# A change to a kernel

A Trainium2 kernel in raw Bass. Each change is traced through the code before it is run; then its result is given, and at the end why.

## The inputs

The reference program's inputs, by name, type and shape:

~~~text
L0_attn_x: float32 [16, 512, 128]
L0_attn_Wq: float32 [128, 128]
L0_attn_bq: float32 [128]
L0_attn_Wk: float32 [128, 128]
L0_attn_bk: float32 [128]
L0_attn_Wv: float32 [128, 128]
L0_attn_bv: float32 [128]
L0_attn_Wo: float32 [128, 128]
L0_attn_norm_w: float32 [8]
L0_ffn_in_proj_w: float32 [384, 128]
L0_ffn_in_proj_b: float32 [384]
L0_ffn_out_proj_w: float32 [128, 128]
L0_ffn_out_proj_b: float32 [128]
L0_ffn_ln1_g: float32 [128]
L0_ffn_ln1_b: float32 [128]
L0_ffn_ln2_g: float32 [128]
L0_ffn_ln2_b: float32 [128]
L0_ffn_wg: float32 [128, 8]
L0_ffn_w1: float32 [8, 128, 512]
L0_ffn_b1: float32 [8, 512]
L0_ffn_w2: float32 [8, 512, 128]
L0_ffn_b2: float32 [8, 128]
~~~

## The kernel

This version passes the check below. Parts that the changes do not touch are left out, as marked.

~~~python
from contextlib import ExitStack
import numpy as np
import concourse.bass as bass
from concourse import mybir
ALU = mybir.AluOpType
ACT = mybir.ActivationFunctionType
F32 = mybir.dt.float32
BF16 = mybir.dt.bfloat16
AX = mybir.AxisListType.X
P = 128
D = 128
LB, NS = 16, 512
TT = 4
# ... lines 14 to 19 stand in the diff
E, FF = 8, 512
CAP = LB * NS // E
LN_EPS = 1e-5
RMS_EPS = float(np.finfo(np.float32).eps)
NEG = -1e30
class Batch:
    def __init__(self, i, off):
        self.i, self.off = i, off
    def next(self, n=1):
        return Batch(self.i, self.off + n)
    def prev(self):
        return Batch(self.i, self.off - 1)
    @property
    def number(self):
        return self.i * 2 + self.off
    @property
    def parity(self):
        return self.off % 2
class Signal:
    def __init__(self, sem, per):
        self.sem, self.per = sem, per
    def by(self, b, n=None):
        const = b.off * self.per + (self.per if n is None else n) + 1
        if isinstance(b.i, int):
            return max(b.i * 2 * self.per + const, 1)
        assert const >= 1, "a wait below one"
        return b.i * (2 * self.per) + const
class Phase:
    pass
def start(eng, signals):
    for sig in signals:
        eng.sem_inc(sig.sem, 1)
# ... lines 52 to 58 stand in the diff
    parts, loads = {}, []
    for pack, rows in PACKS.items():
        size = sum(int(np.prod(shape)) for _, shape in rows)
        whole = sb("pack_" + pack, [P, size])
        src = t["pack_" + pack]
        loads.append((whole[:], src.rearrange("(a n) -> a n", a=1).broadcast_to([P, size]) if pack == "wide" else src))
        at = 0
        for name, shape in rows:
            n = int(np.prod(shape))
# ... lines 68 to 75 left out
def build(nc, t):
    ctx = ExitStack()
    with ctx:
        def sb(name, shape, dt=F32):
            return ctx.enter_context(nc.sbuf_tensor(name, shape, dt))
        def sem(name):
            return ctx.enter_context(nc.semaphore(name))
        bank = [ctx.enter_context(nc.psum_tensor(f"bank{i}", [P, 512], F32)) for i in range(8)]
        loaded, loads = packs(sb, t)
        ident = loaded["ident"]
        wqkvT = loaded["wqkvT"]
        woT = loaded["woT"]
# ... lines 88 to 91 left out
        wg = loaded["wg"]
        bqkv = loaded["bqkv"]
        bcol = loaded["bcol"]
        pbcol = sb("pbcol", [P, 1])
        ln = loaded["ln"]
        nw = loaded["norm_w"]
        trig = loaded["trig"]
        b1T = loaded["b1T"]
# ... lines 100 to 105 stand in the diff
        first = loaded["first"]
        mhalf = sb("mhalf", [P, TT])
        lneps = sb("lneps", [P, TT])
        b2m = sb("b2m", [TT * E, D + TT])
# ... lines 110 to 114 left out
            everything["sb"] = lambda name, shape, dt=F32: early.enter_context(nc.sbuf_tensor(name, shape, dt))
            everything["sem"] = lambda name: lasting.enter_context(nc.semaphore(name))
            soft = softmax_attention(nc, t, bank, everything)
            prep = preparation(nc, t, bank, everything)
        everything["sb"] = lambda name, shape, dt=F32: lasting.enter_context(nc.sbuf_tensor(name, shape, dt))
        squared = squared_attention_and_experts(nc, t, bank, everything)
        program(nc, lasting.enter_context(nc.Block()), prep, soft, squared)
def program(nc, block, prep, soft, squared):
    Turn, TURNS, AHEAD, LAST = squared.Turn, squared.TURNS, squared.AHEAD, squared.LAST
    two = range(2)
    b0 = Batch(0, 0)
    IN_LOOP = (NB - 4) // 2
    after_loop = [Batch(0, o) for o in range(2 * IN_LOOP + 1, NB + 1)]
    LASTB = NB // 2 - 1
    def T(name):
        return Turn(b0, AHEAD, name)
    @block.sync
    def _(sp):
        soft.load(Batch(0, 0))
        soft.load(Batch(0, 1))
        start(sp, [*soft.signals, *squared.signals])
        for o in range(2, 6):
            soft.load(Batch(0, o))
        with sp.Fori(0, NB // 2 - 3) as i:
            for o in two:
                soft.load(Batch(i, o + 6))
                soft.store(Batch(i, o))
        for o in two:
# ... lines 143 to 156 stand in the diff
    @block.tensor
    def _(pe):
        prep.first_in(pe)
        soft.zeros_in(pe)
# ... lines 161 to 176 left out
        for c in range(TT):
            squared.pe_qkv(b0, c, T(f"qkv'{c}"))
        soft.pe_step(s15)
        soft.pe_step(s16)
        prep.tables_in(pe)
        squared.pe_turn_qk(b0, 0, T("q'"))
        squared.pe_turn_qk(b0, 1, T("k'"))
        squared.pe_y1T(b0, T("y1T'"))
# ... lines 185 to 190 stand in the diff
                squared.pe_body(Batch(i, o), TURNS)
        squared.pe_body(Batch(LASTB, 1), LAST)
    @block.scalar
    def _(act):
# ... lines 195 to 204 left out
        s13, s14, s15, s16 = after_loop
        soft.act_step(s13)
        squared.act_xT(b0, T("xT'"))
        soft.act_step(s14)
# ... lines 209 to 219 stand in the diff
        squared.act_body(b0, TURNS)
        with act.Fori(0, LASTB) as i:
            for o in (1, 2):
                squared.act_body(Batch(i, o), TURNS)
        squared.act_body(Batch(LASTB, 1), LAST)
    @block.gpsimd
    def _(pool):
        zero = pool.to_reg(0.0)
# ... lines 228 to 249 left out
        squared.pool_body(b0, zero, before=False)
# ... lines 251 to 254 left out
        squared.pool_body(last_b, zero, more=False)
# ... lines 256 to 258 left out
    def _(dve):
# ... lines 260 to 276 left out
        squared.dve_xn(b0)
        soft.dve_step(s14)
        for c in range(TT):
            squared.dve_qkv(b0, c, T(f"qkv'{c}"))
        soft.dve_step(s15)
        squared.dve_ms(b0)
        prep.tables_in(dve)
        squared.dve_qn(b0)
        squared.dve_swap(b0)
# ... lines 286 to 291 stand in the diff
        squared.dve_res(b0)
        soft.memory_free(dve)
        squared.dve_body(b0, TURNS, before=False)
        with dve.Fori(0, LASTB) as i:
            for o in (1, 2):
                squared.dve_body(Batch(i, o), TURNS)
        last_b = Batch(LASTB, 1)
        squared.dve_body(last_b, LAST)
        squared.dve_ln2(last_b, Turn(last_b, LAST, "bias"))
# ... lines 301 to 303 left out
def preparation(nc, t, bank, m):
    opT, mexp, cpad, rope, nw, b2m, trig, b1T = (m[k] for k in ("opT", "mexp", "cpad", "rope", "nw", "b2m", "trig", "b1T"))
    pe, act, pool, dve = nc.tensor, nc.scalar, nc.gpsimd, nc.vector
    FC = FF // P
    sb, sem = m["sb"], m["sem"]
# ... lines 309 to 312 left out
    B_PB, B_C, B_M = bank[5], bank[5], bank[6:8]
    first_loaded, rest_loaded, experts_loaded = sem("first_loaded"), sem("rest_loaded"), sem("experts_loaded")
    b1pad_zeroed, rope_ready, b1pad_ready, pb_full, pb_ready = (
        sem(n) for n in ("b1pad_zeroed", "rope_ready", "b1pad_ready", "pb_full", "pb_ready"))
    m_full, m_read, c_full, c_ready, cpad_ready = (
        sem(n) for n in ("m_full", "m_read", "c_full", "c_ready", "cpad_ready"))
    early, *rest = m["loads"]
    rest += [(m["upper"][:], t["c_upper"]), (b2m[:], t["b2m"])]
    def act_loads():
        act.dma_start(*early).then_inc(first_loaded, 16)
        for to, src in rest:
            act.dma_start(to, src).then_inc(rest_loaded, 16)
# ... lines 325 to 327 left out
    def first_in(eng):
        eng.wait_ge(first_loaded, 16)
    def rest_in(eng):
        eng.wait_ge(rest_loaded, 16 * len(rest))
# ... lines 332 to 343 left out
    def pe_experts():
        for e in range(E):
# ... lines 346 to 349 left out
            for c in range(FC):
                last = nc.tensor.matmul(B_M[e % 2][:, 0:D], w1T[:, e, c, :], w2[:, e, c, :],
# ... lines 352 to 355 left out
        for e in range(E):
            for c in range(FC):
                last = nc.tensor.matmul(B_C[0:TT * E, 0:D], b1pad[:, e, c, :], w2[:, e, c, :],
# ... lines 359 to 385 left out
    phase = Phase()
    phase.act_loads = act_loads
    phase.first_in = first_in
    phase.rest_in = rest_in
    phase.pool_fill = pool_fill
    phase.pe_column = pe_column
    phase.dve_column = dve_column
    phase.pe_experts = pe_experts
    phase.dve_zero = dve_zero
    phase.dve_tables = dve_tables
    phase.dve_experts = dve_experts
    phase.tables_in = tables_in
    return phase
def softmax_attention(nc, t, bank, m):
# ... lines 400 to 402 left out
    sb, sem = m["sb"], m["sem"]
    sp, pe, act, pool, dve = nc.sync, nc.tensor, nc.scalar, nc.gpsimd, nc.vector
    def sig(name, per=1):
        return Signal(sem(name), per)
    two = range(2)
    xs = [sb(f"xs{i}", [P, TT, D]) for i in two]
    stats = sb("stats", [P, TT, 6])
    mv = sb("mv", [P, TT, 2])
    rstd = sb("rstd", [P, TT])
    mr = sb("mr", [P, TT])
    nb = sb("nb", [P, TT])
    xn = sb("xn", [P, TT, D])
    xT = [sb(f"xT{i}", [P, TT * P]) for i in two]
# ... lines 416 to 440 left out
    s = {n: sig("a_" + n, per) for n, per in dict(
        stats=TT, mv=TT, veps=1, rstd=1, mr=1, nb=1, xn=TT, xT_full=1, xT=1, xb=1, q_full=1, q=1, k_full=1, k=HB, v_full=1, v=1,
# ... lines 443 to 446 left out
    B_XT, B_Q, B_K, B_V, B_S, B_O, B_Y = *bank[0:6], bank[6:8]
# ... lines 448 to 451 left out
            sp.wait_ge(s["xn"].sem, s["xn"].by(b.next(-2)))
# ... lines 453 to 459 left out
    def turn_x(b):
        pe.wait_ge(s["xn"].sem, s["xn"].by(b))
        pe.wait_ge(s["xT"].sem, s["xT"].by(b.prev()))
        for c in range(TT):
            last = nc.tensor.transpose(B_XT[:, c * P:(c + 1) * P], xn[:, c, :], ident[:])
        last.then_inc(s["xT_full"].sem, 1)
    def project_qk(b):
        pe.wait_ge(s["xT"].sem, s["xT"].by(b))
# ... lines 468 to 471 left out
    def project_v(b):
        pe.wait_ge(s["v"].sem, s["v"].by(b.prev()))
        for c in range(TT):
            last = nc.tensor.matmul(B_V[:, c * D:(c + 1) * D], xT[b.parity][:, c * P:(c + 1) * P],
                                    ipT[:, 2 * D:3 * D], start=True, stop=True)
        last.then_inc(s["v_full"].sem, 1)
    def scores(b):
# ... lines 479 to 481 left out
        for c in range(TT):
            for k in range(4):
                a = c * P + 32 * k
                last = nc.tensor.matmul(B_S[32 * k:32 * k + 32, c * P:(c + 1) * P], qT[:, a:a + 32],
                                        kTm[:, :, a:a + 32], start=True, stop=True)
        last.then_inc(s["sc_full"].sem, 1)
    def values(b):
# ... lines 489 to 491 left out
        for c in range(TT):
            for h in range(HB):
                last = nc.tensor.matmul(B_O[32 * h:32 * h + 32, c * P:(c + 1) * P], v[b.parity][:, c, 32 * h:32 * h + 32],
                                        pT[:, c * HB + h, :], start=True, stop=True)
        last.then_inc(s["o_full"].sem, 1)
    def output(b):
# ... lines 498 to 500 left out
        for c in range(TT):
            nc.tensor.matmul(B_Y[b.parity][:, c * D:(c + 1) * D], oT[:, c * P:(c + 1) * P], opT[:], start=True, stop=False)
            last = nc.tensor.matmul(B_Y[b.parity][:, c * D:(c + 1) * D], xb[b.parity][:, c * P:(c + 1) * P], ident[:],
# ... lines 504 to 522 left out
        nc.scalar.activation(xT[b.parity][:], B_XT[:], ACT.Copy).then_inc(s["xT"].sem, 1)
# ... lines 524 to 548 left out
                                 scale=rstd[:, c:c + 1]).then_inc(s["xn"].sem, 1)
# ... lines 550 to 571 left out
        pool.wait_ge(s["mv"].sem, s["mv"].by(b))
        pool.wait_ge(s["xn"].sem, s["xn"].by(b.prev()))
        nc.gpsimd.tensor_tensor(rstd[:], mv[:, :, 1], lneps[:], ALU.add).then_inc(s["veps"].sem, 1)
        pool.wait_ge(s["veps"].sem, s["veps"].by(b))
        nc.gpsimd.tensor_tensor(rstd[:], rstd[:], mhalf[:], ALU.pow).then_inc(s["rstd"].sem, 1)
        pool.wait_ge(s["rstd"].sem, s["rstd"].by(b))
# ... lines 578 to 624 left out
            nc.vector.bn_stats(stats[:, c, :], xs[b.parity][:, c, :]).then_inc(s["stats"].sem, 1)
        dve.wait_ge(s["stats"].sem, s["stats"].by(b))
        dve.sem_inc(alone, 1)
        for c in range(TT):
            nc.vector.bn_aggr(mv[:, c, :], stats[:, c, :]).then_inc(s["mv"].sem, 1)
    def copy_xb(b):
        dve.wait_ge(s["xT"].sem, s["xT"].by(b))
# ... lines 632 to 677 left out
    def k_bank_free(eng):
        eng.wait_ge(s["k"].sem, s["k"].by(Batch(0, NB - 1)))
    def v_s_banks_free(eng):
        eng.wait_ge(s["v"].sem, s["v"].by(Batch(0, NB - 1)))
        eng.wait_ge(s["sc"].sem, s["sc"].by(Batch(0, NB - 1)))
    def banks_free(eng):
        eng.wait_ge(s["yn"].sem, s["yn"].by(Batch(0, NB - 1)))
    def memory_free(eng):
        eng.wait_ge(s["y1"].sem, s["y1"].by(Batch(0, NB - 1)))
        for o in two:
            eng.wait_ge(stored[o].sem, 16 * (NB // 2) + 1)
    phase = Phase()
    phase.signals = [*s.values(), zeroed, *stored]
    phase.load = load
    phase.store = store
    phase.all_stored = all_stored
    phase.pe_step = pe_step
    phase.act_step = act_step
    phase.pool_step = pool_step
    phase.dve_step = dve_step
    phase.pool_zero = pool_zero
    phase.zeros_in = zeros_in
    phase.banks_free = banks_free
    phase.k_bank_free = k_bank_free
    phase.v_s_banks_free = v_s_banks_free
    phase.memory_free = memory_free
    return phase
# ... lines 705 to 710 stand in the diff
    W = OFF * DA
    sb, sem = m["sb"], m["sem"]
    sp, pe, act, pool, dve = nc.sync, nc.tensor, nc.scalar, nc.gpsimd, nc.vector
    two = range(2)
    pat = [sb(f"pat{i}", [P, HA, P]) for i in two]
    fk = [sb(f"fk{i}", [P, HA, OFF, DA]) for i in two]
    fq = [sb(f"fq{i}", [P, HA, OFF, DA]) for i in two]
    fqT = [sb(f"fqT{i}", [P, FB, P]) for i in two]
    state = [sb(f"state{i}", [P, FB, D]) for i in two]
    y1 = [sb(f"b_y1_{i}", [P, TT, D]) for i in two]
# ... lines 721 to 725 left out
    outs = [sb(f"outs{i}", [P, TT, D]) for i in two]
    sq = sb("sq", [P, TT, H2, DA])
    qn = sb("qn", [P, TT, H2, DA])
    t1 = sb("t1", [P, TT, H2, DA])
    t2 = sb("t2", [P, TT, H2, DA])
    qr = sb("qr", [P, TT, 2 * D])
    qT = sb("b_qT", [P, TT * P])
# ... lines 733 to 738 stand in the diff
    xn = sb("b_xn", [P, TT, D])
    res = [sb(f"res{i}", [P, TT, D]) for i in two]
    xT = sb("b_xT", [P, TT * P])
    qkv = [sb(f"qkv{i}", [P, TT, 3 * D]) for i in two]
    ms, lnv, r0, va, ra, rb, rc, rr = (sb(n, [P, TT, H2]) for n in ("ms", "lnv", "r0", "va", "ra", "rb", "rc", "rr"))
    zT = sb("zT", [P, TT * P])
    lg = sb("lg", [P, TT, E])
# ... lines 746 to 756 left out
    w = [sb(f"w{i}", [P, TT, E]) for i in two]
    wT = sb("wT", [TT * E, P])
    stats2, mv2, rstd2 = sb("stats2", [P, TT, 6]), sb("mv2", [P, TT, 2]), sb("rstd2", [P, TT])
    S_BANKS, G_BANKS, ST_A, ST_B, B_Z = bank[0:2], bank[2:5], bank[5], bank[6], bank[7]
    x_loaded = [sem(f"b_x_loaded{i}") for i in two]
    y_loaded = [sem(f"b_y_loaded{i}") for i in two]
# ... lines 763 to 778 stand in the diff
    MOVED = {"xT'": ("xT", 1, 1), "q'": ("qT", 1, 1), "k'": ("kg", GA, 1), "y1T'": ("y1T", 1, 1), "lg'": ("lg", 1, 1),
             "rank'": ("carry", 1, 1), "wT": ("wT", 1, 0), "bias": ("ym", 1, 0), "out": ("zo", 1, 0)}
    MOVED.update({f"qkv'{c}": ("qkv", c + 1, 1) for c in range(TT)})
    MOVED.update({f"fq{c}{h}": ("fqT", 2 * c - 1 + (h == "b"), 0) for c in range(1, TT) for h in "ab"})
# ... lines 783 to 794 left out
            signal, n, ahead = MOVED[before]
            self.prior = s[signal]
            self.moved = self.prior.by(of.next() if ahead else of, n)
    xv = x.rearrange("b (c p) d -> b p c d", p=P)
# ... lines 799 to 804 stand in the diff
        sp.dma_start(xs[b.parity][:], xv[b.number]).then_inc(x_loaded[b.parity], 16)
    def load_y1(b):
        if not (isinstance(b.i, int) and b.number < 2):
            sp.wait_ge(s["acc"].sem, s["acc"].by(b.prev().prev(), TT * E - E + 1))
        sp.dma_start(y1[b.parity][:], yv[b.number]).then_inc(y_loaded[b.parity], 16)
    def store(b):
        sp.wait_ge(s["outs"].sem, s["outs"].by(b))
        sp.dma_start(ov[b.number], outs[b.parity][:]).then_inc(stored[b.parity].sem, 16)
    def all_stored():
        for o in two:
            sp.wait_ge(stored[o].sem, 16 * (NB // 2) + 1)
    def pe_xT(b, turn):
        pe.wait_ge(s["xn"].sem, s["xn"].by(b))
        pe.wait_ge(turn.prior.sem, turn.moved)
        to = turn.to
        for c in range(TT):
            last = nc.tensor.transpose(to[:, c * P:(c + 1) * P], xn[:, c, :], ident[:])
        last.then_inc(passed, 1)
    def pe_qkv(b, c, turn):
        pe.wait_ge(s["xT"].sem, s["xT"].by(b))
        pe.wait_ge(turn.prior.sem, turn.moved)
        to = turn.to
        nc.tensor.matmul(to[:, 0:3 * D], xT[:, c * P:(c + 1) * P], wqkvT[:], start=True, stop=True).then_inc(passed, 1)
    def pe_turn_qk(b, which, turn):
        pe.wait_ge(s["qr"].sem, s["qr"].by(b))
        pe.wait_ge(turn.prior.sem, turn.moved)
        to = turn.to
# ... lines 832 to 848 stand in the diff
        for k in range(FB):
            turn = turns[k // 4]
            if k % 4 == 0:
                pe.wait_ge(turn.prior.sem, turn.moved)
                to = turn.to
            last = nc.tensor.transpose(to[:, k % 4 * P:(k % 4 + 1) * P], fq[(c + 1) % 2][:].rearrange("p h o i -> p (h o i)")[:, k * P:(k + 1) * P], ident[:])
            if k in (3, FB - 1):
                last.then_inc(passed, 1)
    def pe_state(b, c):
# ... lines 858 to 862 left out
        for k in range(FB):
            to = ST_A[:, k * P:(k + 1) * P] if k < 4 else ST_B[:, 0:P]
            last = nc.tensor.matmul(to, fk[c % 2][:].rearrange("p h o i -> p (h o i)")[:, k * P:(k + 1) * P],
                                    qkv[b.parity][:, c, 2 * D:3 * D], start=(c == 0 and k in (0, 4)), stop=(c == TT - 2),
                                    skip_group_check=True)
        last.then_inc(s["st_full"].sem, 1)
    def pe_values(b, c):
        if c == 0:
            pe.wait_ge(s["z"].sem, s["z"].by(b.prev()))
        else:
            pe.wait_ge(s["z"].sem, s["z"].by(b, c))
            pe.wait_ge(s["fqT"].sem, s["fqT"].by(b, 2 * c))
            pe.wait_ge(s["state"].sem, s["state"].by(b, 2 * c))
            for k in range(FB):
                nc.tensor.matmul(B_Z[:, 0:P], state[(c - 1) % 2][:, k, :], fqT[(c + 1) % 2][:, k, :], start=(k == 0), stop=False,
                                 skip_group_check=True)
        pe.wait_ge(s["vm"].sem, s["vm"].by(b))
        pe.wait_ge(s["masked"].sem, s["masked"].by(b, GA * (c + 1)))
        for j in range(GA):
            for g in range(GA):
                last = nc.tensor.matmul(B_Z[32 * g:32 * g + 32, 0:P], vm[b.parity][:, c, g * GA + j, :],
                                        pat[c % 2][:, g * GA + j, :], start=(c == 0 and j == 0), stop=(j == GA - 1),
                                        skip_group_check=True)
        last.then_inc(s["z_full"].sem, 1)
    def pe_out(b, turn):
        pe.wait_ge(s["z"].sem, s["z"].by(b))
        pe.wait_ge(turn.prior.sem, turn.moved)
        to = turn.to
        for c in range(TT):
            last = nc.tensor.matmul(to[:, c * D:(c + 1) * D], zT[:, c * P:(c + 1) * P], woT[:], start=True, stop=True)
        last.then_inc(passed, 1)
    def pe_y1T(b, turn):
        pe.wait_ge(y_loaded[b.parity], b.i * 16 + 16 * (b.off // 2 + 1))
        pe.wait_ge(turn.prior.sem, turn.moved)
        to = turn.to
        for c in range(TT):
            last = nc.tensor.transpose(to[:, c * P:(c + 1) * P], y1[b.parity][:, c, :], ident[:])
        last.then_inc(passed, 1)
    def pe_logits(b, turn):
        pe.wait_ge(s["y1T"].sem, s["y1T"].by(b))
        pe.wait_ge(turn.prior.sem, turn.moved)
        to = turn.to
        for c in range(TT):
            last = nc.tensor.matmul(to[:, c * E:(c + 1) * E], y1T[b.parity][:, c * P:(c + 1) * P], wg[:], start=True, stop=True)
        last.then_inc(passed, 1)
    def pe_rank(b, turn):
        pe.wait_ge(s["ohb"].sem, s["ohb"].by(b))
        pe.wait_ge(turn.prior.sem, turn.moved)
        to = turn.to
# ... lines 912 to 915 left out
        for c in range(TT):
            last = nc.tensor.matmul(to[:, TT * E:(TT + 1) * E], ones[:], o2[:, c * E:(c + 1) * E], start=False, stop=(c == TT - 1),
                                    skip_group_check=True)
        last.then_inc(passed, 1)
# ... lines 920 to 922 left out
        to = turn.to
        nc.tensor.transpose(to[0:TT * E, 0:P], w[b.parity][:].rearrange("p c e -> p (c e)"), ident[:]).then_inc(passed, 1)
    def pe_expert(b, c, half, turn):
        pe.wait_ge(turn.prior.sem, turn.moved)
        to = turn.to
        nc.tensor.matmul(to[:], y1T[b.parity][:, c * P:(c + 1) * P], mexp[:, half * 512:(half + 1) * 512], start=True, stop=True)\
            .then_inc(passed, 1)
    def pe_bias(b, turn):
        pe.wait_ge(s["wT"].sem, s["wT"].by(b))
        pe.wait_ge(turn.prior.sem, turn.moved)
        to = turn.to
        for c in range(TT):
            last = nc.tensor.matmul(to[:, c * D:(c + 1) * D], wT[:], cpad[:, c, :], start=True, stop=True)
        last.then_inc(passed, 1)
    def pe_body(b, names):
# ... lines 938 to 976 stand in the diff
            pe_turn_qk(n, 1, T("k'"))
        pe_expert(b, 3, 1, T("y3b"))
        pe_values(b, 3)
        pe_bias(b, T("bias"))
        pe_out(b, T("out"))
    def act_xT(b, turn):
        act.wait_ge(passed, turn.full)
        src = turn.to
        act.wait_ge(s["qkv"].sem, s["qkv"].by(b.prev()))
# ... lines 986 to 994 stand in the diff
        nc.scalar.activation(sq[:].rearrange("p c h d -> p c (h d)"), qkv[b.parity][:, :, 0:2 * D], ACT.Square).then_inc(s["sq"].sem, 1)
    def act_rsqrt(b):
        act.wait_ge(s["ms"].sem, s["ms"].by(b))
        act.wait_ge(s["rr"].sem, s["rr"].by(b.prev()))
        nc.scalar.activation(lnv[:], ms[:], ACT.Ln, bias=eps[:], scale=1.0 / DA).then_inc(s["lnv"].sem, 1)
        act.wait_ge(s["lnv"].sem, s["lnv"].by(b))
        nc.scalar.activation(r0[:], lnv[:], ACT.Exp, scale=-0.5).then_inc(s["r0"].sem, 1)
    def act_double(b):
        act.wait_ge(s["qr"].sem, s["qr"].by(b))
        src = qr[:].rearrange("p c (h d) -> p (c h) d", d=DA)
        to = qd[b.parity][:].rearrange("p c h d -> p (c h) d")
        nc.scalar.activation(to[:, :, 0:DA], src, ACT.Copy).then_inc(s["qd"].sem, 1)
        nc.scalar.activation(to[:, :, DA:DA + OFF - 1], src[:, :, 0:OFF - 1], ACT.Copy).then_inc(s["qd"].sem, 1)
    def act_qT(b, turn):
        act.wait_ge(passed, turn.full)
        act.wait_ge(s["qm"].sem, s["qm"].by(b.prev()))
        nc.scalar.activation(qT[:], turn.to[:], ACT.Copy).then_inc(s["qT"].sem, 1)
    def act_kg(b, turn):
        act.wait_ge(passed, turn.full)
        src = turn.to
# ... lines 1015 to 1029 stand in the diff
            act.wait_ge(passed, turn.full)
            src = turn.to
            if c == 3:
                act.wait_ge(s["z_full"].sem, s["z_full"].by(b, c - 1))
            else:
                act.wait_ge(s["z_full"].sem, s["z_full"].by(b.prev()))
            wide = 4 if k == 0 else FB - 4
            nc.scalar.activation(fqT[(c + 1) % 2][:, 4 * k:4 * k + wide, :].rearrange("p k q -> p (k q)"), src[:, 0:wide * P],
                                 ACT.Copy).then_inc(s["fqT"].sem, 1)
    def act_zT(b, c):
        act.wait_ge(s["z_full"].sem, s["z_full"].by(b, c + 1))
        act.wait_ge(s["zo"].sem, s["zo"].by(b.prev()))
        nc.scalar.activation(zT[:, c * P:(c + 1) * P], B_Z[:, 0:P], ACT.Copy).then_inc(s["z"].sem, 1)
    def act_y1T(b, turn):
        act.wait_ge(passed, turn.full)
        src = turn.to
        act.wait_ge(s["acc"].sem, s["acc"].by(b.prev().prev()))
        nc.scalar.activation(y1T[b.parity][:], src[:], ACT.Copy).then_inc(s["y1T"].sem, 1)
# ... lines 1048 to 1051 left out
    def act_wT(b, turn):
        act.wait_ge(passed, turn.full)
        src = turn.to
        act.wait_ge(s["ym"].sem, s["ym"].by(b.prev()))
        nc.scalar.activation(wT[:], src[0:TT * E, 0:P], ACT.Copy).then_inc(s["wT"].sem, 1)
    def act_body(b, names):
# ... lines 1058 to 1097 stand in the diff
        nc.gpsimd.tensor_tensor(rstd[:], mv[:, :, 1], lneps[:], ALU.add).then_inc(s["veps"].sem, 1)
        pool.wait_ge(s["veps"].sem, s["veps"].by(b))
        nc.gpsimd.tensor_tensor(rstd[:], rstd[:], mhalf[:], ALU.pow).then_inc(s["rstd"].sem, 1)
    def pool_newton(b):
        pool.wait_ge(s["ms"].sem, s["ms"].by(b))
        pool.sem_inc(alone, 1)
        nc.gpsimd.tensor_scalar(va[:], ms[:], 1.0 / DA, RMS_EPS, ALU.mult, ALU.add).then_inc(s["va"].sem, 1)
        pool.wait_ge(s["r0"].sem, s["r0"].by(b))
        nc.gpsimd.tensor_tensor(ra[:], r0[:], r0[:], ALU.mult).then_inc(s["ra"].sem, 1)
        pool.wait_ge(s["va"].sem, s["va"].by(b))
        pool.wait_ge(s["ra"].sem, s["ra"].by(b))
        nc.gpsimd.tensor_tensor(rb[:], ra[:], va[:], ALU.mult).then_inc(s["rb"].sem, 1)
        pool.wait_ge(s["rb"].sem, s["rb"].by(b))
        pool.sem_inc(alone, 1)
        nc.gpsimd.tensor_scalar(rc[:], rb[:], -0.5, 1.5, ALU.mult, ALU.add).then_inc(s["rc"].sem, 1)
        pool.wait_ge(s["rc"].sem, s["rc"].by(b))
        pool.wait_ge(s["qn"].sem, s["qn"].by(b.prev()))
        nc.gpsimd.tensor_tensor(rr[:], rc[:], r0[:], ALU.mult).then_inc(s["rr"].sem, 1)
    def pool_cos(b):
        pool.wait_ge(s["qn"].sem, s["qn"].by(b))
        pool.wait_ge(s["qr"].sem, s["qr"].by(b.prev()))
        for c in range(TT):
            nc.gpsimd.tensor_tensor(t1[:, c], qn[:, c], rope[:, 0, c, :].unsqueeze(1).broadcast_to([P, H2, DA]), ALU.mult).then_inc(s["t1"].sem, 1)
# ... lines 1121 to 1126 left out
    def pool_gain(b):
        pool.wait_ge(s["z2"].sem, s["z2"].by(b))
        pool.wait_ge(s["outs"].sem, s["outs"].by(b.prev()))
        nc.gpsimd.tensor_tensor(zg[:], z[:], ln[:, 2, :].unsqueeze(1).broadcast_to([P, TT, D]), ALU.mult).then_inc(s["zg"].sem, 1)
    def pool_body(b, zero, more=True, before=True):
# ... lines 1132 to 1139 left out
        pool_mask(b, 1, zero)
        pool_mask(b, 2, zero)
        if more:
            pool_newton(n)
            pool_cos(n)
        pool_mask(b, 3, zero)
    def pool_zero():
        for i in two:
            nc.gpsimd.memset(vm[i][:], 0.0)
            last = nc.gpsimd.memset(kg[i][:], 0.0)
# ... lines 1150 to 1155 stand in the diff
        for c in range(TT):
            nc.vector.bn_stats(stats[:, c, :], xs[b.parity][:, c, :]).then_inc(s["stats"].sem, 1)
        dve.wait_ge(s["stats"].sem, s["stats"].by(b))
        dve.sem_inc(alone, 1)
        for c in range(TT):
            nc.vector.bn_aggr(mv[:, c, :], stats[:, c, :]).then_inc(s["mv"].sem, 1)
    def dve_xn(b):
        dve.wait_ge(s["rstd"].sem, s["rstd"].by(b))
        dve.wait_ge(s["xT"].sem, s["xT"].by(b.prev()))
        dve.wait_ge(s["xxn"].sem, s["xxn"].by(b.prev()))
        for c in range(TT):
            nc.vector.tensor_scalar(xn[:, c, :], xs[b.parity][:, c, :], mv[:, c, 0:1], rstd[:, c:c + 1],
                                    ALU.subtract, ALU.mult).then_inc(s["xn"].sem, 1)
    def dve_res(b):
        dve.wait_ge(s["xn"].sem, s["xn"].by(b))
        dve.wait_ge(s["zo"].sem, s["zo"].by(b.prev().prev()))
        nc.vector.tensor_tensor(res[b.parity][:], xs[b.parity][:], xn[:], ALU.add).then_inc(s["xxn"].sem, 1)
        dve.wait_ge(s["xxn"].sem, s["xxn"].by(b))
        nc.vector.tensor_tensor(res[b.parity][:], res[b.parity][:], ln[:, 3, :].unsqueeze(1).broadcast_to([P, TT, D]),
                                ALU.add).then_inc(s["res"].sem, 1)
    def dve_qkv(b, c, turn):
        dve.wait_ge(passed, turn.full)
        src = turn.to
# ... lines 1179 to 1181 left out
        nc.vector.tensor_tensor(qkv[b.parity][:, c, :], src[:, 0:3 * D], bqkv[:], ALU.add).then_inc(s["qkv"].sem, 1)
    def dve_ms(b):
        dve.wait_ge(s["sq"].sem, s["sq"].by(b))
        dve.wait_ge(s["rr"].sem, s["rr"].by(b.prev()))
        nc.vector.tensor_reduce(ms[:], sq[:], AX, ALU.add).then_inc(s["ms"].sem, 1)
    def dve_qn(b):
        dve.wait_ge(s["rr"].sem, s["rr"].by(b))
        dve.wait_ge(s["qr"].sem, s["qr"].by(b.prev()))
        nc.vector.tensor_tensor(qn[:], qkv[b.parity][:, :, 0:2 * D].rearrange("p c (h d) -> p c h d", d=DA),
                                rr[:].unsqueeze(3).broadcast_to([P, TT, H2, DA]), ALU.mult).then_inc(s["qn"].sem, 1)
    def dve_swap(b):
        dve.wait_ge(s["qn"].sem, s["qn"].by(b))
        for e in two:
            nc.vector.tensor_tensor(t2[:, :, :, e::2], qn[:, :, :, 1 - e::2],
                                    rope[:, 1, :, e::2].unsqueeze(2).broadcast_to([P, TT, H2, DA // 2]), ALU.mult).then_inc(s["t2"].sem, 1)
# ... lines 1197 to 1200 left out
        dve.wait_ge(s["kg"].sem, s["kg"].by(b.prev()))
# ... lines 1202 to 1205 left out
        dve.wait_ge(s["pat"].sem, s["pat"].by(b.prev().prev()))
        for j in range(GA):
            nc.vector.tensor_scalar(qm[b.parity][:, j, :], qT[:], jmask[:, j:j + 1], None, ALU.mult).then_inc(s["qm"].sem, 1)
    def features(to, b, c, which):
        wide = H2 * (DA + OFF - 1)
        base = (c * H2 + which * HA) * (DA + OFF - 1)
# ... lines 1212 to 1229 left out
    def dve_state(b, c):
        dve.wait_ge(s["st_full"].sem, s["st_full"].by(b, c + 1))
        if c == 2:
            dve.wait_ge(s["z_full"].sem, s["z_full"].by(b, 2))
        else:
            dve.wait_ge(s["z_full"].sem, s["z_full"].by(b.prev()))
        nc.vector.tensor_tensor(state[c % 2][:, 0:4, :], ST_A[:].rearrange("p (k d) -> p k d", k=4), featw[:, 0:4, :], ALU.mult)\
            .then_inc(s["state"].sem, 1)
        nc.vector.tensor_tensor(state[c % 2][:, 4, :], ST_B[:, 0:P], featw[:, 4, :], ALU.mult).then_inc(s["state"].sem, 1)
    def dve_gate(b, turn):
        dve.wait_ge(passed, turn.full)
        src = turn.to
        dve.wait_ge(s["sh"].sem, s["sh"].by(b.prev()))
        nc.vector.tensor_copy(lg[:].rearrange("p c e -> p (c e)"), src[:, 0:TT * E]).then_inc(s["lg"].sem, 1)
        dve.wait_ge(s["lg"].sem, s["lg"].by(b))
# ... lines 1245 to 1262 left out
    def dve_rank(b, turn):
        dve.wait_ge(passed, turn.full)
        src = turn.to
# ... lines 1266 to 1274 left out
    def dve_expert(b, c, half, turn):
        dve.wait_ge(passed, turn.full)
        src = turn.to
# ... lines 1278 to 1287 left out
    def dve_ln2(b, turn):
        dve.wait_ge(passed, turn.full)
        src = turn.to
# ... lines 1291 to 1304 left out
    def dve_residual(b, turn):
        dve.wait_ge(passed, turn.full)
        dve.wait_ge(s["outs"].sem, s["outs"].by(b.prev()))
        nc.vector.tensor_tensor(zo[:], turn.to[:].rearrange("p (c d) -> p c d", c=TT), res[b.parity][:], ALU.add).then_inc(s["zo"].sem, 1)
# ... lines 1309 to 1315 left out
    def dve_body(b, names, before=True):
        def T(name):
            return Turn(b, names, name)
        n, p, more = b.next(), b.prev(), names is TURNS
# ... lines 1320 to 1337 left out
        if more:
            dve_qkv(n, 0, T("qkv'0"))
            dve_qkv(n, 1, T("qkv'1"))
            dve_res(n)
        dve_state(b, 1)
        dve_expert(b, 1, 0, T("y1a"))
        if more:
            dve_qkv(n, 2, T("qkv'2"))
            dve_qkv(n, 3, T("qkv'3"))
        dve_fk(b, 2)
        dve_fq(b, 3)
        dve_expert(b, 1, 1, T("y1b"))
# ... lines 1350 to 1357 stand in the diff
            dve_swap(n)
        dve_expert(b, 2, 1, T("y2b"))
        if more:
            dve_rank(n, T("rank'"))
            dve_rope(n)
        dve_expert(b, 3, 0, T("y3a"))
        if more:
            dve_qm(n)
        dve_expert(b, 3, 1, T("y3b"))
# ... lines 1367 to 1372 stand in the diff
    phase.pe_xT = pe_xT
    phase.pe_qkv = pe_qkv
    phase.pe_turn_qk = pe_turn_qk
    phase.pe_y1T = pe_y1T
    phase.pe_logits = pe_logits
    phase.pe_rank = pe_rank
    phase.pe_body = pe_body
    phase.act_xT = act_xT
    phase.act_vm = act_vm
    phase.act_square_qk = act_square_qk
    phase.act_rsqrt = act_rsqrt
    phase.act_double = act_double
    phase.act_qT = act_qT
    phase.act_kg = act_kg
    phase.act_y1T = act_y1T
    phase.act_gate = act_gate
    phase.act_body = act_body
    phase.pool_rstd = pool_rstd
    phase.pool_newton = pool_newton
    phase.pool_cos = pool_cos
    phase.pool_rstd2 = pool_rstd2
    phase.pool_gain = pool_gain
    phase.pool_body = pool_body
    phase.pool_zero = pool_zero
    phase.zeros_in = zeros_in
    phase.dve_stats = dve_stats
    phase.dve_xn = dve_xn
    phase.dve_res = dve_res
    phase.dve_qkv = dve_qkv
    phase.dve_ms = dve_ms
    phase.dve_qn = dve_qn
    phase.dve_swap = dve_swap
    phase.dve_rope = dve_rope
    phase.dve_qm = dve_qm
    phase.dve_gate = dve_gate
    phase.dve_gate_sum = dve_gate_sum
    phase.dve_rank = dve_rank
    phase.dve_ln2 = dve_ln2
    phase.dve_residual = dve_residual
    phase.dve_norm2 = dve_norm2
    phase.dve_out = dve_out
    phase.dve_body = dve_body
    phase.Turn = Turn
    phase.TURNS = TURNS
    phase.AHEAD = AHEAD
    phase.LAST = LAST
    return phase
def constants():
# ... lines 1421 to 1424 left out
    cos, sin = np.cos(ang), np.sin(ang)
    sin[:, 0::2] *= -1
    trig = np.stack([cos, sin]).reshape(2, TT, P, DA).transpose(2, 0, 1, 3)
    row, col = np.arange(P)[:, None], np.arange(P)[None, :]
    f = np.arange(FB * P)
    weight = np.array([1, 2, 2, 2, 1], np.float32)[(f // DA) % OFF] / DA ** 2
    featw = (f[:, None] // (OFF * DA) == col // DA) * weight[:, None]
    return {
        "ident": np.eye(P, dtype=np.float32),
# ... lines 1434 to 1439 stand in the diff
    }
_INS = ["attn_x", "attn_Wq", "attn_bq", "attn_Wk", "attn_bk", "attn_Wv", "attn_bv", "attn_Wo", "attn_norm_w",
        "ffn_in_proj_w", "ffn_in_proj_b", "ffn_out_proj_w", "ffn_out_proj_b", "ffn_ln1_g", "ffn_ln1_b",
        "ffn_ln2_g", "ffn_ln2_b", "ffn_wg", "ffn_w1", "ffn_b1", "ffn_w2", "ffn_b2"]
def laid_out(inputs):
    g = {n.split("_", 1)[1]: np.asarray(inputs["L0_" + n]) for n in _INS}
    fc = FF // P
    arrays = {
        "x": g["x"], "b2m": np.concatenate([np.tile(g["b2"], (TT, 1)), np.arange(TT * E)[:, None] // E == np.arange(TT)[None, :]], 1),
# ... lines 1449 to 1479 left out
~~~

## The check

Each version is built for the chip and then run in the instruction-level simulator with its race detector on. The run must end, and the outputs must be finite and agree with the reference within bounds. A version can fail by a data race, a semaphore race, a deadlock, NaN or inf, wrong values, a read of memory that it has not written, or a refusal by the build. The simulator fills memory that was never written with NaN and refuses most reads of bytes that still belong to an earlier tile. The race detector takes semaphore waits and drains, with what follows from them, as order. Queue order serves between TensorE's matmuls and transposes, except in the row-tile case below; on another engine it does not order a compute instruction's write after an earlier compute instruction's read, whatever the distance. It also counts as data races, when nothing orders them, two engines on one PSUM bank and 32-partition quadrant, reads included; two matmuls from different row tiles of one tiling mode into one bank and quadrant; and two Pool instructions in which different Q7 cores both read or both write the same 16 partitions, the cores being counted from each operand's start partition. A wait on an engine's compute instruction covers its earlier compute instructions. Most reads of SBUF or PSUM bytes last written under another tensor's name are refused, padding included.

## Change 1, to the kernel above

~~~diff
--- before.py
+++ after.py
@@ -14,6 +14,7 @@
 NB = LB * NS // (TT * P)
 HA, DA = 16, 8
 HB, DB = 4, 32
+ST = 32
 GA = 4
 OFF = 5
 FB = HA * OFF * DA // P
@@ -52,7 +53,7 @@
 PACKS = {
     "early": [("ident", (P,)), ("ipT", (3 * D,)), ("opT", (D,)), ("bcol", (4,)), ("blockmask", (32,))],
     "wide": [("ln", (4, D)), ("bqkv", (3 * D,)), ("norm_w", (DA,))],
-    "weights": [("wqkvT", (3 * D,)), ("woT", (D,)), ("wg", (E,)), ("trig", (2, TT, DA)), ("featw", (FB, D)), ("jmask", (GA,)),
+    "weights": [("wqkvT", (3 * D,)), ("woT", (D,)), ("wg", (E,)), ("trig", (2, TT, DA)), ("featw", (FB, D)), ("jmask", (GA,)), ("revmask", (P,)),
                 ("first", (E,)), ("b1T", (E, FF // P))],
 }
 def packs(sb, t):
@@ -100,6 +101,7 @@
         rope = sb("rope", [P, 2, TT, DA])
         featw = loaded["featw"]
         jmask = loaded["jmask"]
+        revmask = loaded["revmask"]
         blockmask = loaded["blockmask"]
         upper = sb("upper", [P, P], BF16)
         ones = sb("ones", [P, P], BF16)
@@ -143,14 +145,17 @@
             squared.load_x(Batch(0, o))
         for o in range(NB - 6, NB):
             soft.store(Batch(0, o))
+        squared.turn_strips(b0)
         soft.all_stored()
         for o in two:
             squared.load_y1(Batch(0, o))
         with sp.Fori(0, LASTB) as i:
             for o in two:
+                squared.turn_strips(Batch(i, o + 1))
                 squared.load_x(Batch(i, o + 2))
                 squared.load_y1(Batch(i, o + 2))
                 squared.store(Batch(i, o))
+        squared.turn_strips(Batch(LASTB, 1))
         for o in two:
             squared.store(Batch(LASTB, o))
         squared.all_stored()
@@ -185,6 +190,7 @@
         squared.pe_logits(b0, T("lg'"))
         squared.pe_rank(b0, T("rank'"))
         soft.banks_free(pe)
+        squared.scores_zeroed(pe)
         squared.pe_body(b0, TURNS)
         with pe.Fori(0, LASTB) as i:
             for o in (1, 2):
@@ -209,11 +215,11 @@
         squared.act_square_qk(b0)
         soft.act_step(s15)
         squared.act_rsqrt(b0)
-        squared.act_vm(b0)
         soft.act_step(s16)
         squared.act_double(b0)
         squared.act_qT(b0, T("q'"))
         squared.act_kg(b0, T("k'"))
+        squared.act_vm(b0)
         squared.act_y1T(b0, T("y1T'"))
         squared.act_gate(b0)
         soft.memory_free(act)
@@ -286,6 +292,7 @@
         soft.dve_step(s16)
         squared.dve_rope(b0)
         squared.dve_qm(b0)
+        squared.dve_zero_scores()
         squared.dve_gate(b0, T("lg'"))
         squared.dve_gate_sum(b0)
         squared.dve_rank(b0, T("rank'"))
@@ -705,6 +712,7 @@
 def squared_attention_and_experts(nc, t, bank, m):
     ident, wqkvT, woT, mexp, cpad, wg, bqkv, ln, rope, featw, jmask = (
         m[k] for k in ("ident", "wqkvT", "woT", "mexp", "cpad", "wg", "bqkv", "ln", "rope", "featw", "jmask"))
+    revmask = m["revmask"]
     upper, ones, first, mhalf, lneps, eps, carry = (m[k] for k in ("upper", "ones", "first", "mhalf", "lneps", "eps", "carry"))
     x, y1_dram, out = t["x"], t["y1"], t["out"]
     H2 = 2 * HA
@@ -733,6 +741,7 @@
     qm = [sb(f"qm{i}", [P, GA, TT * P]) for i in two]
     qd = [sb(f"qd{i}", [P, TT, H2, DA + OFF - 1]) for i in two]
     vm = [sb(f"vm{i}", [P, TT, HA, 32]) for i in two]
+    vrev = sb("vrev", [P, TT, D // 2])
     kg = [sb(f"kg{i}", [P, GA, TT * P]) for i in two]
     xs = [sb(f"b_xs{i}", [P, TT, D]) for i in two]
     stats, mv, rstd = sb("b_stats", [P, TT, 6]), sb("b_mv", [P, TT, 2]), sb("b_rstd", [P, TT])
@@ -763,16 +772,17 @@
     stored = [Signal(sem(f"b_stored{i}"), 0) for i in two]
     passed = sem("passed")
     zeroed = Signal(sem("b_zeroed"), 1)
+    scores_zero = sem("scores_zero")
     alone = sem("b_alone")
     s = {n: Signal(sem("b_" + n), per) for n, per in dict(
-        stats=TT, mv=TT, veps=1, rstd=1, xn=TT, xxn=1, res=1, xT=1, qkv=TT, qkv_used=1, vm=TT, sq=1, ms=1, lnv=1, r0=1,
+        stats=TT, mv=TT, veps=1, rstd=1, xn=TT, xxn=1, res=1, xT=1, qkv=TT, qkv_used=1, vm=2 * TT, vrev=64, sq=1, ms=1, lnv=1, r0=1,
         va=1, ra=1, rb=1, rc=1, rr=1, qn=1, t1=TT, t2=2, qr=1, qd=2, qT=1, qm=GA, kg=GA, q_used=1,
         fk=TT - 1, fq=TT - 1, fqT=2 * (TT - 1), st_full=TT - 1, state=2 * (TT - 1),
         s_full=HA, pat=HA, masked=HA, z_full=TT, z=TT, y1T=1, lg=1, top=1, sh=1, ge=1, gs=1, gr=1,
         pick=1, best=1, oh=1, ohb=1, loc=1, keep=1, w=1, carry=1, wT=1, acc=TT * E, ym=1,
         stats2=TT, mv2=TT, veps2=1, rstd2=1, z2=TT, zg=1, zo=1, outs=1).items()}
     TURNS = ["wT", "y0a", "fq1a", "fq1b", "xT'", "y0b", "qkv'0", "qkv'1", "y1T'", "fq2a", "fq2b", "y1a", "qkv'2", "qkv'3", "y1b",
-             "lg'", "y2a", "fq3a", "fq3b", "y2b", "rank'", "y3a", "q'", "k'", "y3b", "bias", "out"]
+             "lg'", "fq3a", "fq3b", "y2a", "y2b", "rank'", "y3a", "q'", "k'", "y3b", "bias", "out"]
     AHEAD = ["xT'", "qkv'0", "qkv'1", "qkv'2", "qkv'3", "q'", "k'", "y1T'", "lg'", "rank'"]
     assert sorted(AHEAD) == sorted(n for n in TURNS if "'" in n)
     LAST = [n for n in TURNS if "'" not in n]
@@ -799,6 +809,11 @@
     yv = y1_dram.rearrange("b (c p) d -> b p c d", p=P)
     ov = out.rearrange("b (c p) d -> b p c d", p=P)
     LASTB = NB // 2 - 1
+    def turn_strips(b):
+        sp.wait_ge(s["qkv"].sem, s["qkv"].by(b))
+        for r in range(P // ST):
+            a, z = ST * r, P - ST * (r + 1)
+            sp.dma_start(vrev[z:z + ST, :, :], qkv[b.parity][a:a + ST, :, 2 * D + D // 2:3 * D]).then_inc(s["vrev"].sem, 16)
     def load_x(b):
         if not (isinstance(b.i, int) and b.number < 2):
             sp.wait_ge(s["res"].sem, s["res"].by(b.prev().prev()))
@@ -832,17 +847,21 @@
         for c in range(TT):
             last = nc.tensor.transpose(to[:, c * P:(c + 1) * P], qr[:, c, which * D:(which + 1) * D], ident[:])
         last.then_inc(passed, 1)
-    def pe_scores(b, c):
+    def pe_scores(b, c, half):
         pe.wait_ge(s["qm"].sem, s["qm"].by(b))
         pe.wait_ge(s["kg"].sem, s["kg"].by(b))
-        for g in range(GA):
-            n = c * GA + g
+        for rev in two:
+            g = half + 2 * rev
+            n = c * GA + 2 * half + rev
             if n >= 2:
                 pe.wait_ge(s["pat"].sem, s["pat"].by(b, n - 1))
             else:
                 pe.wait_ge(s["pat"].sem, s["pat"].by(b.prev()))
-            last = nc.tensor.matmul(S_BANKS[n % 2][:].rearrange("p (j q) -> p j q", j=GA), kg[b.parity][:, g, c * P:(c + 1) * P],
-                                    qm[b.parity][:, :, c * P:(c + 1) * P], start=True, stop=True)
+            to = S_BANKS[rev][:].rearrange("p (j q) -> p j q", j=GA)
+            for r in range(P // ST):
+                a = P - ST * (r + 1) if rev else ST * r
+                last = nc.tensor.matmul(to[a:a + ST, :, ST * r:P], kg[b.parity][:, g, c * P + ST * r:c * P + ST * (r + 1)],
+                                        qm[b.parity][:, :, c * P + ST * r:(c + 1) * P], start=True, stop=True, skip_group_check=True)
             last.then_inc(s["s_full"].sem, 1)
     def pe_fq(b, c, turns):
         pe.wait_ge(s["fq"].sem, s["fq"].by(b, c))
@@ -938,39 +957,44 @@
         def T(name):
             return Turn(b, names, name)
         n, more = b.next(), names is TURNS
-        pe_scores(b, 0)
+        pe_scores(b, 0, 0)
         pe_wT(b, T("wT"))
         pe_expert(b, 0, 0, T("y0a"))
+        pe_scores(b, 0, 1)
         pe_fq(b, 1, (T("fq1a"), T("fq1b")))
         pe_state(b, 0)
         if more:
             pe_xT(n, T("xT'"))
+        pe_scores(b, 1, 0)
         pe_values(b, 0)
         pe_expert(b, 0, 1, T("y0b"))
-        pe_scores(b, 1)
+        pe_scores(b, 1, 1)
         if more:
             pe_qkv(n, 0, T("qkv'0"))
             pe_qkv(n, 1, T("qkv'1"))
             pe_y1T(n, T("y1T'"))
         pe_fq(b, 2, (T("fq2a"), T("fq2b")))
         pe_state(b, 1)
+        pe_scores(b, 2, 0)
         pe_expert(b, 1, 0, T("y1a"))
         if more:
             pe_qkv(n, 2, T("qkv'2"))
+        pe_values(b, 1)
+        if more:
             pe_qkv(n, 3, T("qkv'3"))
-        pe_values(b, 1)
+        pe_scores(b, 2, 1)
         pe_expert(b, 1, 1, T("y1b"))
-        pe_scores(b, 2)
         if more:
             pe_logits(n, T("lg'"))
-        pe_expert(b, 2, 0, T("y2a"))
         pe_fq(b, 3, (T("fq3a"), T("fq3b")))
         pe_state(b, 2)
+        pe_scores(b, 3, 0)
+        pe_expert(b, 2, 0, T("y2a"))
         pe_values(b, 2)
+        pe_scores(b, 3, 1)
         pe_expert(b, 2, 1, T("y2b"))
         if more:
             pe_rank(n, T("rank'"))
-        pe_scores(b, 3)
         pe_expert(b, 3, 0, T("y3a"))
         if more:
             pe_turn_qk(n, 0, T("q'"))
@@ -986,9 +1010,12 @@
         nc.scalar.activation(xT[:], src[:], ACT.Copy).then_inc(s["xT"].sem, 1)
     def act_vm(b):
         act.wait_ge(s["qkv"].sem, s["qkv"].by(b))
-        for c in range(TT):
-            to = bass.AP(vm[b.parity], c * HA * 32, [[TT * HA * 32, P], [GA * 32, GA], [32 + DA, GA], [1, DA]])
-            nc.scalar.activation(to, qkv[b.parity][:, c, 2 * D:3 * D].rearrange("p (g j d) -> p g j d", g=GA, j=GA), ACT.Copy).then_inc(s["vm"].sem, 1)
+        act.wait_ge(s["vrev"].sem, s["vrev"].by(b))
+        for c in range(TT):
+            for rev in two:
+                to = bass.AP(vm[b.parity], (c * HA + rev * HA // 2) * 32, [[TT * HA * 32, P], [GA * 32, GA // 2], [32 + DA, GA], [1, DA]])
+                src = vrev[:, c, :] if rev else qkv[b.parity][:, c, 2 * D:2 * D + D // 2]
+                nc.scalar.activation(to, src.rearrange("p (g j d) -> p g j d", g=GA // 2, j=GA), ACT.Copy).then_inc(s["vm"].sem, 1)
     def act_square_qk(b):
         act.wait_ge(s["qkv"].sem, s["qkv"].by(b))
         act.wait_ge(s["ms"].sem, s["ms"].by(b.prev()))
@@ -1015,15 +1042,16 @@
         for g in range(GA):
             r = slice(32 * g, 32 * g + 32)
             nc.scalar.activation(kg[b.parity][r, g, :], src[r, :], ACT.Copy).then_inc(s["kg"].sem, 1)
-    def act_square(b, c):
-        for g in range(GA):
-            n = GA * c + g
+    def act_square(b, c, half):
+        for rev in two:
+            g = half + 2 * rev
+            n = c * GA + 2 * half + rev
             act.wait_ge(s["s_full"].sem, s["s_full"].by(b, n + 1))
-            if g == 0 and c >= 2:
+            if n % GA == 0 and c >= 2:
                 act.wait_ge(s["z_full"].sem, s["z_full"].by(b, c - 1))
-            elif g == 0:
+            elif n % GA == 0:
                 act.wait_ge(s["z_full"].sem, s["z_full"].by(b.prev(), TT - 1 + c))
-            nc.scalar.activation(pat[c % 2][:, g * GA:(g + 1) * GA, :].rearrange("p j q -> p (j q)"), S_BANKS[n % 2][:],
+            nc.scalar.activation(pat[c % 2][:, g * GA:(g + 1) * GA, :].rearrange("p j q -> p (j q)"), S_BANKS[rev][:],
                                  ACT.Square, scale=1.0 / DA).then_inc(s["pat"].sem, 1)
     def act_fqT(b, c, turns):
         for k, turn in enumerate(turns):
@@ -1058,40 +1086,50 @@
         def T(name):
             return Turn(b, names, name)
         n, more = b.next(), names is TURNS
-        act_square(b, 0)
+        act_square(b, 0, 0)
         act_wT(b, T("wT"))
+        act_square(b, 0, 1)
         act_fqT(b, 1, (T("fq1a"), T("fq1b")))
         if more:
             act_xT(n, T("xT'"))
+        act_square(b, 1, 0)
         act_zT(b, 0)
-        act_square(b, 1)
+        act_square(b, 1, 1)
         if more:
             act_y1T(n, T("y1T'"))
         act_fqT(b, 2, (T("fq2a"), T("fq2b")))
+        act_square(b, 2, 0)
+        act_zT(b, 1)
+        act_square(b, 2, 1)
         if more:
             act_square_qk(n)
-        act_zT(b, 1)
-        act_square(b, 2)
+        act_fqT(b, 3, (T("fq3a"), T("fq3b")))
         if more:
             act_rsqrt(n)
             act_gate(n)
-        act_fqT(b, 3, (T("fq3a"), T("fq3b")))
+        act_square(b, 3, 0)
         if more:
             act_vm(n)
         act_zT(b, 2)
-        act_square(b, 3)
+        act_square(b, 3, 1)
         if more:
             act_double(n)
             act_qT(n, T("q'"))
             act_kg(n, T("k'"))
         act_zT(b, 3)
     def pool_mask(b, c, zero):
-        for g in range(GA):
-            pool.wait_ge(s["pat"].sem, s["pat"].by(b, GA * c + g + 1))
+        for n in range(GA):
+            pool.wait_ge(s["pat"].sem, s["pat"].by(b, GA * c + n + 1))
             pool.sem_inc(alone, 1)
-            part = pat[c % 2][:, g * GA:(g + 1) * GA, :]
-            nc.gpsimd.affine_select(out=part, in_=part, compare_op=ALU.is_ge, fill=zero, base=0,
-                                    pattern=[[0, GA], [1, P]], channel_multiplier=-1).then_inc(s["masked"].sem, 1)
+            half, rev = n // 2, n % 2
+            g = half + 2 * rev
+            heads = pat[c % 2][:, g * GA:(g + 1) * GA, :]
+            if rev:
+                last = nc.gpsimd.tensor_tensor(heads, heads, revmask[:].unsqueeze(1).broadcast_to([P, GA, P]), ALU.mult)
+            else:
+                last = nc.gpsimd.affine_select(out=heads, in_=heads, compare_op=ALU.is_ge, fill=zero, base=0,
+                                               pattern=[[0, GA], [1, P]], channel_multiplier=-1)
+            last.then_inc(s["masked"].sem, 1)
     def pool_rstd(b):
         pool.wait_ge(s["mv"].sem, s["mv"].by(b))
         pool.wait_ge(s["xn"].sem, s["xn"].by(b.prev()))
@@ -1150,6 +1188,11 @@
         last.then_inc(zeroed.sem, 1)
     def zeros_in(eng):
         eng.wait_ge(zeroed.sem, zeroed.by(Batch(0, 0)))
+    def dve_zero_scores():
+        for i in two:
+            nc.vector.memset(S_BANKS[i][:], 0.0).then_inc(scores_zero, 1)
+    def scores_zeroed(eng):
+        eng.wait_ge(scores_zero, 2)
     def dve_stats(b):
         dve.wait_ge(x_loaded[b.parity], b.i * 16 + 16 * (b.off // 2 + 1))
         dve.wait_ge(s["veps"].sem, s["veps"].by(b.prev()))
@@ -1350,8 +1393,8 @@
         if more:
             dve_ms(n)
             dve_gate(n, T("lg'"))
+        dve_state(b, 2)
         dve_expert(b, 2, 0, T("y2a"))
-        dve_state(b, 2)
         if more:
             dve_gate_sum(n)
             dve_qn(n)
@@ -1367,6 +1410,9 @@
     phase = Phase()
     phase.signals = [*s.values(), zeroed, *stored]
     phase.load_x = load_x
+    phase.turn_strips = turn_strips
+    phase.dve_zero_scores = dve_zero_scores
+    phase.scores_zeroed = scores_zeroed
     phase.load_y1 = load_y1
     phase.store = store
     phase.all_stored = all_stored
@@ -1434,6 +1480,7 @@
         "trig": np.ascontiguousarray(trig, dtype=np.float32),
         "featw": np.ascontiguousarray(featw.reshape(FB, P, P).transpose(1, 0, 2), dtype=np.float32),
         "jmask": (row // DA % GA == np.arange(GA)[None, :]).astype(np.float32),
+        "revmask": (P - ST - row // ST * ST + row % ST <= col).astype(np.float32),
         "blockmask": np.where(row // LB % 2 == np.arange(32)[None, :] // LB, 0.0, NEG).astype(np.float32),
         "upper": (row < col).astype(mybir.dt.np(BF16)),
         "first": np.broadcast_to(E - np.arange(E), (P, E)).astype(np.float32).copy(),
~~~

### Trace

1. Hunks in order.
- `ST = 32`. `revmask` (128 words) joins the "weights" pack, `build` and `squared`.
- SP gains `turn_strips` for b0, per loop half, and for batch 15.
- PE waits `scores_zeroed`. `act_vm(b0)` moves after `act_kg`. DVE gains `dve_zero_scores` (banks 0 and 1).
- `vrev` [128,4,64], semaphore `vrev` (64 per batch), `scores_zero`, and `vm` now 2*TT.
- TURNS puts fq3a and fq3b before y2a.
- `pe_scores`, `act_square` take a half; scores are written in 32-row strips.
- `act_vm` reads `vrev` for heads 8..15. `pool_mask` multiplies by `revmask` for g of 2 and 3.
- `pe_body`, `act_body` are reordered; `dve_state(b, 2)` goes before y2a. The `revmask` constant is added.

2. `revmask`. The pack grows by 512 bytes and `vrev` adds 1024 bytes per partition; the other printed tensors leave ample room. How `everything` and the packed array are filled is left out. The bytes arrive in the "weights" load. Pool reads them only after `pat`, which follows PE's scores, `qm` and `jmask` from the same pack. DVE's use of that pack therefore precedes Pool's read through the semaphore chain.

3. `vrev` placement. Squared tensors reuse softmax memory, and `turn_strips(b0)` runs before `soft.all_stored()`. Does `vrev` overlap a live softmax tensor? It lies directly after `vm` and before `kg`. `pool_zero` writes both neighbours, and `act_kg(b0)` and `act_vm(b0)` write them before `memory_free(act)`. An address between those two is as far from the reused part as they are.

4. Strip geometry. r=0: key rows 0..31 of `qkv` go to `vrev[96:128]`; r=3: rows 96..127 go to 0..31. Scores with rev=1 put key strip r at a=128-32(r+1), so r=0 gives 96. The two agree. The mask for row p keeps 96-32(p//32)+p%32 <= col; row 96 is key 0, row 0 is key 96. Correct. In `act_vm`, rev starts at HA//2*32 = 256 words, which is g=2 with step GA*32 = 128, and the source columns 2D+64..3D are heads 8..15. It gives 8 increments per batch, matching `vm=2 * TT`.

5. Matmul shapes. lhsT is [128,32]; rhs is [128,4,128-32r]; the output has 32 partitions at a, 4 by 128-32r columns, at most 512 in one bank. The row tile is always the full one, so only column tiles differ. `start=True` clears bits of one quadrant of the bank, and each strip has its own quadrant. No stale sum arises.

6. Unwritten columns. `act_square` reads the whole bank. Strip r leaves columns below 32r untouched. Bank 0 always holds rev=0 and bank 1 always rev=1, so the untouched set is fixed, and `memset(S_BANKS[i][:], 0.0)` wrote it under the same tensor name. TensorE start bits do not change data. The zeros stay, and the masks zero them too.

7. Is that memset ordered after softmax's use of banks 0 and 1? `dve_qm` reads `qT`, produced by `act_qT`, after `act_step(s16)` on ACT; its wait lies in elided lines. `qT` itself follows q' on PE, which waits `qr`, produced by `dve_rope` after DVE's s16 step. Waits on those cover every earlier read on ACT and DVE. The turns use banks 2..4. PE then waits `scores_zero` at 2, and the two memsets each add 1. The dtype is fp32, legal for PSUM.

8. Score ring. n=c*4+2*half+rev, so n%2=rev. n=2 waits pat 1 (n=0 done); n=15 waits pat 14; n=0,1 wait for all of the previous batch. `act_square` goes through the same n. At n%4==0 it waits z_full for c-2, or (prev, 3) and (prev, 4): the last readers of `pat[c%2]`. Pool's g mapping for n=0..3 is 0,2,1,3, the same as ACT's. `masked` totals 4 per c, and `pe_values` waits for all.

9. Pool multiply. Two SBUF inputs, output in place, everything starting at partition 0, so each core has its own partitions. The step-0 broadcast form is already used by `pool_cos`. The read needs `pat`, which is waited.

10. `vrev` semaphore. Base 1, four DMAs of 16: batch 0 reaches 65, batch 1 129. The Trainium skill's DMA page warns that in-flight DMAs sharing a semaphore can satisfy a wait early. ACT only waits full totals. Can batch b+1 DMAs start before ACT's wait for b? They wait qkv(b+1), which follows pe_qkv, then xT(b+1), issued on ACT after `act_vm(b)`. A completion there covers the `vrev` reads and the wait. So neither a mixed count nor an overwrite can occur. The same chain protects `qkv[parity]` from DVE at b+2 while the DMA reads it.

11. SP progress. The loop does strips(b+1), load_x(b+2), load_y1(b+2), store(b). Could load_x(b+2) now be held too long? It waits qkv(b+1), made in body b; x(b+2) serves `n` of body b+1. Strips(b+2) sits behind store(b), hence outs(b). `dve_out` of the previous batch must be in the elided front part of `dve_body`, since the printed tail has none; `act_vm(b+2)` comes late in body b+1. It depends on nothing from that vm. Strips cover 1..14 in the loop, then 15. In the prologue, strips(0) waits for softmax stores, whose ACT work is before `act_vm(b0)`.

12. Deadlock by hand, middle body. PE order of turns: lg', fq3a, fq3b, y2a, y2b, rank' equals TURNS; the other turns match too. With three banks, fq3a's prior is qkv'3, fq3b's is y1b, y2a's is lg'. DVE does y1b, then ms and gate (lg'), then state 2, then y2a. PE issues lg', fq3, state 2, scores(3,0), y2a: no cross. ACT: square(2,0), zT 1, square(2,1), square_qk, fqT 3, rsqrt, gate, square(3,0), vm, zT 2, square(3,1). square(2,0) needs z_full 1, from values 0. PE issues values 1 before scores(2,1), and scores(2,1) needs pat 9 from square(2,0). fqT 3 needs z_full 2, already issued. rsqrt needs ms, which needs `sq`, earlier on ACT. scores(3,1) needs pat 13 from square(3,0), and `vm` needs only SP. mask 3 follows `pool_cos`, which needs qn after y2a; PE asks for it at values 3, after k'. No cycle.

13. Moved buffers. fqT[0] for c=3 is guarded by z_full(b,2); state[0] for c=2 by z_full(b,2). `vm[n.parity]` was last read by values 3 of batch b-1, before z_full of b which ACT has waited for.

14. Weighing. No printed line fails. The riskiest access is ACT's full-bank read of the partly written score banks, closed by `squared.scores_zeroed(pe)` with the fixed bank per rev; next is `vrev` reuse, closed by the qkv wait. What remains is elided wiring and waits. The forecast is a pass.

Verdict before the run: it passes the check (chance of passing: 83 in 100).

### Result

The version passed the check.

## Why change 1 passed

A near version failed with a data race:

~~~text
RaceCondition: Serialization hazard (Pool instruction with Q7 core 6 reading SBUF partitions 96-111 then Pool instruction with Q7 core 0 reading SBUF partitions 96-111): the earlier instruction is Pool instruction #208 and engine Pool is only synchronized with Pool instructions through #206 when the current instruction issues; two Q7 cores both reading, or both writing, the same 16 SBUF partitions at the same time can corrupt data and hang the Pool engine (seen on trn2 hardware). Make the Pool engine wait for the earlier instruction's completion before it issues the current one.
Earlier instruction:
[cut]
~~~

From that version to this one (the hunks that bear on the fault; 4 others are left out):

~~~diff
--- before.py
+++ after.py
@@ -1125,8 +1126,5 @@
             heads = pat[c % 2][:, g * GA:(g + 1) * GA, :]
             if rev:
-                for r in range(P // ST):
-                    part = heads[P - ST * (r + 1):P - ST * r, :, ST * r:ST * (r + 1)]
-                    last = nc.gpsimd.affine_select(out=part, in_=part, compare_op=ALU.is_ge, fill=zero, base=0,
-                                                   pattern=[[0, GA], [1, ST]], channel_multiplier=-1)
+                last = nc.gpsimd.tensor_tensor(heads, heads, revmask[:].unsqueeze(1).broadcast_to([P, GA, P]), ALU.mult)
             else:
                 last = nc.gpsimd.affine_select(out=heads, in_=heads, compare_op=ALU.is_ge, fill=zero, base=0,
@@ -1483,4 +1481,5 @@
         "featw": np.ascontiguousarray(featw.reshape(FB, P, P).transpose(1, 0, 2), dtype=np.float32),
         "jmask": (row // DA % GA == np.arange(GA)[None, :]).astype(np.float32),
+        "revmask": (P - ST - row // ST * ST + row % ST <= col).astype(np.float32),
         "blockmask": np.where(row // LB % 2 == np.arange(32)[None, :] // LB, 0.0, NEG).astype(np.float32),
         "upper": (row < col).astype(mybir.dt.np(BF16)),
~~~

The easiest place to break was the mask on the reversed heads. The rule, stated by the message and the check, is that two Pool instructions must not let different Q7 cores read, or write, the same 16 partitions unless Pool waits for the earlier one. Cores are counted from each operand's start partition.

The near version masked `rev` heads by strips, `heads[P - ST * (r + 1):P - ST * r, :, ST * r:ST * (r + 1)]`. Strip r=0 starts at partition 96, so core 0 takes 96-111. An operand that starts at 0 gives 96-111 to core 6. The message shows core 6 and then core 0 there, with Pool synchronized only through #206 and not #208. The pair is likely a full-height `affine_select` followed by the first strip. `pool.wait_ge(s["pat"].sem, ...)` waits for ACT, not for the previous Pool mask.

This version keeps every mask operand at partition 0: `nc.gpsimd.tensor_tensor(heads, heads, revmask[:]...)` beside the `affine_select` on whole `heads`. Core k then always serves 16k to 16k+15, so no Pool wait is needed. The values stay right because `revmask` holds `P - ST - row // ST * ST + row % ST <= col`, which gives row 96 key 0 and row 0 key 96, matching `vrev` and the score strips. The pass covers the simulator; a chip run is not run.

The trace in hindsight. The forecast was right. Step 9 decided it: all operands of the new multiply start at partition 0, so each core keeps its own partitions. That is exactly what the near version lacked, though the weighing ranked the partly written score banks and `vrev` reuse higher.

The recount agrees: `vrev` waits of 65 and 129, pat 9 and pat 13, strips 1 to 14 and then 15.

Steps 2, 3, 7 and 11 leaned partly on left-out lines: how the packed array is filled, where memory is reused, the wait on `qT` in `dve_qm`, and the place of `dve_out`. The pass settles these for the simulator: `revmask` arrives, no bytes clash at `vrev`, the zeroing of banks 0 and 1 is ordered, and SP does not hang.

To carry over. When a Pool operation is split into partition strips or made whole again, count the Q7 cores from each operand's start partition against every earlier Pool instruction that Pool is not yet synchronized with, and look for a wait or an explicit drain that covers the earlier one wherever different Q7 cores both read, or both write, the same 16 partitions.
